# A change to a kernel

A Trainium2 kernel in raw Bass. Each change is traced through the code before it is run; then its result is given, and at the end why.

## The inputs

From the reference program:

~~~python
kernel_name = 'mk_adaln_attn_ffn_d1_seqx_r2_f6b2fd'
~~~

The reference program's inputs, by name, type and shape:

~~~text
x: float32 [8, 512, 512]
itok_B_0_30: int32 [8]
condB_zX: float32 [8]
condB_zY: float32 [8]
condB_zR: float32 [8]
L0_cond_weights: float32 [32, 512, 512]
L0_attn_time_maa_k: float32 [1, 1, 512]
L0_attn_time_maa_v: float32 [1, 1, 512]
L0_attn_time_maa_r: float32 [1, 1, 512]
L0_attn_time_maa_g: float32 [1, 1, 512]
L0_attn_time_decay: float32 [16, 1]
L0_attn_time_faaaa: float32 [16, 1]
L0_attn_Wr: float32 [512, 512]
L0_attn_Wk: float32 [512, 512]
L0_attn_Wv: float32 [512, 512]
L0_attn_Wg: float32 [512, 512]
L0_attn_Wo: float32 [512, 512]
L0_attn_ln_w: float32 [512]
L0_attn_ln_b: float32 [512]
L0_ffn_Wr: float32 [512, 8]
L0_ffn_br: float32 [8]
L0_ffn_W1: float32 [8, 512, 512]
L0_ffn_b1: float32 [8, 512]
L0_ffn_W2: float32 [8, 512, 512]
L0_ffn_b2: float32 [8, 512]
~~~

## The kernel

This version passes the check below. Parts that the changes do not touch are left out, as marked.

~~~python
from contextlib import ExitStack
import numpy as np
import concourse.bass as bass
from concourse import mybir
F32 = mybir.dt.float32
F32R = mybir.dt.float32r
I32 = mybir.dt.int32
ACT = mybir.ActivationFunctionType
ALU = mybir.AluOpType
AX = mybir.AxisListType
P = 128
B, T, D = 8, 512, 512
KT = D // P
H, N = 16, 32
G = P // N
E = 8
CAP = B * T // E
EW = D + 4
META_GATE, META_TOKEN = D, D + 1
# ... lines 20 to 23 left out
LAP_ORDER = (1, 2, 0, 3)
RING = 4
C_ID, C_TRI, C_BLK = (128 * i for i in range(3))
# ... lines 27 to 45 left out
class Step:
    def __init__(self, reg, off):
        self.reg, self.off = reg, off
    def __sub__(self, k):
        return Step(self.reg, self.off - k)
    def __add__(self, k):
        return Step(self.reg, self.off + k)
    def at(self, per, k):
        return self.reg * per + (self.off * per + k)
    def exists(self):
        return not isinstance(self.reg, int) or 0 <= self.reg + self.off < B
    def index(self):
        return self.reg + self.off
def wait(eng, sem, value):
    if isinstance(value, int) and value <= 0:
        return
    eng.wait_ge(sem, value)
def build(nc, x, subj, zxyr, wcond, maa, wproj, wo, decay_heads, decay_rows, bonus, ln_wb, router_w,
# ... lines 64 to 67 left out
    with ctx:
        def sb(name, shape, dt=F32):
            return ctx.enter_context(nc.sbuf_tensor(name, shape, dt))
        def sb_a(name, shape, dt=F32):
            return attention_memory.enter_context(nc.sbuf_tensor(name, shape, dt))
        def sb_e(name, shape, dt=F32):
            return experts_memory.enter_context(nc.sbuf_tensor(name, shape, dt))
        def sem(name):
            return ctx.enter_context(nc.semaphore(name))
        cst = sb("cst", [P, CW])
        ones = sb("ones", [P, P])
# ... lines 79 to 91 left out
        lg = sb("lg", [P, 8, KT, E])
        rs = sb("rs", [P, 12, KT])
        cnt = sb("cnt", [P, E])
        base = sb("base", [P, E])
# ... lines 96 to 108 left out
        hs = sb_a("hs", [P, KT, T + 1])
# ... lines 110 to 115 left out
        with ExitStack() as overlaid:
            wo_lo = overlaid.enter_context(nc.sbuf_tensor("wo_lo", [P, KT, D], F32R))
        rbd = sb_a("rbd", [P, KT, G, P])
        rdec = sb_a("rdec", [P, 2, KT, P])
        kdec = sb_a("kdec", [P, D])
        state = sb_a("state", [P, 2, KT, P])
        st_new = kdec
        st_old = sb_a("st_old", [P, D])
# ... lines 124 to 128 left out
        yc = sb_a("yc", [P, 2, D])
        blk_hi = sb_a("blk_hi", [P, P], F32R)
        with ExitStack() as overlaid:
            sq_lo = overlaid.enter_context(nc.sbuf_tensor("sq_lo", [P, 2, D], F32R))
        sq = sb_a("sq", [P, 2, D])
        x1h = sb_a("x1h", [P, KT + 2, D])
        du = sb_a("du", [P, KT, EW])
        rpow = sb_a("rpow", [P, KT, P])
        lv, lq = att[:, 0:2, :], att[:, 2:4, :]
# ... lines 138 to 145 stand in the diff
        attention_memory.close()
        w_raw = sb_e("w_raw", [P, 2, 2, KT, D])
        w_hi = sb_e("w_hi", [P, 2, 2, KT, D], F32R)
        sb_e("under_wo_hi", [P, KT, D])
        rows_sb = sb_e("rows_sb", [P, 2, KT * EW])
        w_lo = sb_e("w_lo", [P, 2, 2, KT, D], F32R)
# ... lines 152 to 156 left out
        res = sb_e("res", [P, 2, KT, D])
        b2_sb = sb_e("b2_sb", [P, 2, D])
        experts_memory.close()
        bank = [ctx.enter_context(nc.psum_tensor(f"bank{i}", [P, 512], F32)) for i in range(8)]
        LOW, HIGH = bank[:4], bank[4:]
        ident = cst[:, C_ID:C_ID + P]
        tri = cst[:, C_TRI:C_TRI + P]
# ... lines 164 to 173 left out
        s_init = sem("s_init")
# ... lines 175 to 178 left out
        s_proj = sem("s_proj")
        s_o = sem("s_o")
# ... lines 181 to 205 left out
        s_rex = sem("s_rex")
        s_diff = sem("s_diff")
        s_mixed = sem("s_mixed")
# ... lines 209 to 215 left out
        s_x1 = sem("s_x1")
        s_lap = sem("s_lap")
        NR = 31
        s_rt = sem("s_rt")
# ... lines 220 to 223 left out
        s_lv = sem("s_lv")
# ... lines 225 to 242 left out
        N_ZERO = 16 * (E + 2)
        N_TAB = 2 + 2 * H + 3
        n_cst, n_cst2 = 7 * 16, 5 * 16
        def used_wait(eng, b, p, tt):
            if tt < KT - 1:
                wait(eng, s_used, b.at(12, 3 * p + tt + 1))
            else:
                wait(eng, s_proj, b.at(16, 4 * p + 4))
# ... lines 251 to 261 stand in the diff
                body(Step(0, b))
            with eng.Fori(0, B - 3) as i:
                body(Step(i, 2))
            for b in range(B - 1, B + 2):
                body(Step(0, b))
        def load_weights(sp, t, e):
            n = t.index() * 2 + e
            sp.dma_start(w_raw[:, e, 0, :, :],
                         w1[bass.ds(n, 1)].rearrange("a (k p) f -> p (a k) f", p=P)).then_inc(s_we[e], 16)
            sp.dma_start(w_raw[:, e, 1, :, :],
                         w2[bass.ds(n, 1)].rearrange("a (k p) f -> p (a k) f", p=P)).then_inc(s_we[e], 16)
        def load_rows(sp, t, e):
# ... lines 274 to 276 left out
            sp.dma_start(b2_sb[:, e, :], b2[bass.ds(n, 1)].to_broadcast([P, D])).then_inc(s_ein[e], 16)
        @block.sync
        def _(sp):
# ... lines 280 to 303 left out
            sp.dma_start(zs[:], zxyr.to_broadcast([P, 3, B])).then_inc(s_cst, 16)
            sp.dma_start(lnwb[:], ln_wb).then_inc(s_cst2, 16)
            sp.dma_start(rw_sb[:], router_w.rearrange("(k p) e -> p k e", p=P)).then_inc(s_cst2, 16)
            sp.dma_start(rb_sb[:], router_b.to_broadcast([P, E])).then_inc(s_cst2, 16)
# ... lines 308 to 315 left out
            def body(b):
                if (b - 1).exists():
                    wait(sp, s_lap, (b - 2).at(20, 20))
                    wait(sp, s_lv, (b - 2).at(4, 4))
                    wait(sp, s_lq, (b - 2).at(4, 4))
                    wait(sp, s_store, (b - 2).at(16, 16))
# ... lines 322 to 327 stand in the diff
                    sp.wait_ge(s_x1, (b - 1).at(4, 4))
                    sp.dma_start(out[bass.ds((b - 1).index() * T, T)].rearrange("(p r) t -> p r t", r=KT),
                                 x1h[:, 1:KT + 1, :]).then_inc(s_store, 16)
                    for lo, hi in ((1, 113), (113, P)):
                        sp.dma_start(x1h[lo:hi, 0, :], x1h[lo - 1:hi - 1, KT, :]).then_inc(s_halo, 16)
                    for lo, hi in ((0, 112), (112, P - 1)):
                        sp.dma_start(x1h[lo:hi, KT + 1, :], x1h[lo + 1:hi + 1, 1, :]).then_inc(s_halo, 16)
                    sp.dma_start(x1h[0:1, 0, :], x1h[0:1, 2, :]).then_inc(s_halo, 16)
                    sp.dma_start(x1h[P - 1:P, KT + 1, :], x1h[P - 1:P, KT - 1, :]).then_inc(s_halo, 16)
# ... lines 337 to 339 left out
            for b in range(2):
                body(Step(0, b))
# ... lines 342 to 351 stand in the diff
                load_rows(sp, Step(0, 0), e)
            with sp.Fori(0, E // 2 - 1) as i:
                for e in range(2):
                    sp.wait_ge(s_wlo, Step(i, 0).at(4, 2 * e + 2))
                    load_weights(sp, Step(i, 1), e)
                for e in range(2):
                    sp.wait_ge(s_etr, Step(i, 0).at(8, 4 * e + 4))
                    sp.wait_ge(s_tok, Step(i, 0).at(8, 4 * e + 4))
                    sp.wait_ge(s_b2, Step(i, 0).at(8, 4 * e + 4))
                    load_rows(sp, Step(i, 1), e)
            sp.wait_ge(s_store, 16 * B)
        @block.tensor
        def _(pe):
# ... lines 365 to 374 left out
            def project(b, p, banks, free, between=None):
                pe.wait_ge(s_plo, p + 1)
                for tt in range(KT):
                    pe.wait_ge(s_mix, b.at(16, 4 * p + tt + 1))
                    j = (4 * p + tt) % RING
                    for m in range(KT):
# ... lines 381 to 388 left out
                        if tt == KT - 1:
                            ins.then_inc(s_proj, 1)
# ... lines 391 to 393 left out
                        between(tt)
            def output_product(b):
# ... lines 396 to 401 stand in the diff
                    else:
                        wait(pe, s_sd, b.at(4, 4))
                        wait(pe, s_st, b.at(5, 5))
                    for k in range(KT):
                        rows_r = slice(r * P, (r + 1) * P)
                        last = split_product(LOW[r][:], z_hi[:, k, rows_r], z_lo[:, k, rows_r], wo_hi[:, k, :],
                                             wo_lo[:, k, :], k == 0, k == KT - 1)
                    last.then_inc(s_o, 1)
            def du_transpose(b):
                if not is_last(b):
                    pe.wait_ge(s_lap, b.at(20, 20))
                    for k in range(KT):
                        if (b + 2).exists():
                            pe.wait_ge(s_pev, (b + 2).at(16, 4 * PG_ + k + 1))
# ... lines 416 to 422 stand in the diff
                    pe.wait_ge(s_lap, b.at(20, 5 * n + 5))
# ... lines 424 to 451 stand in the diff
                    if c > 0:
                        pe.wait_ge(s_mask, b.at(16, 4 * (c - 1) + g + 1))
                    elif (b - 2).exists():
# ... lines 455 to 459 left out
                    pe.matmul(HIGH[g][:], kr[:, 0, g, c * P:(c + 1) * P],
                              rbd[:, g, :, :].rearrange("p i q -> p (i q)"), start=True,
                              stop=True).then_inc(s_sc, 1)
                    if c == 0 and (b - 2).exists():
                        logits(b - 2, g)
            def bank_of_state(b, c):
                if c > 0:
                    wait(pe, s_st, b.at(5, (1, 2)[c - 1]))
                elif (b - 1).exists():
                    pe.wait_ge(s_x1, (b - 1).at(4, 3))
# ... lines 470 to 482 left out
            def bank_of_y(b, c):
                if c >= 2:
                    pe.wait_ge(s_sd, b.at(4, c - 1))
                elif (b - 2).exists():
                    pe.wait_ge(s_rt, (b - 2).at(NR, 1 if c == 0 else 12))
                elif (b - 1).exists():
                    pe.wait_ge(s_x1, (b - 1).at(4, c + 1))
# ... lines 490 to 510 left out
            def variance(b, c):
# ... lines 512 to 515 left out
                pe.matmul(LOW[c % 2][:], blk_hi[:], sq_lo[:, c % 2, :], start=False, stop=True).then_inc(s_var, 1)
            def cond_bank(b, m):
                if m > 0:
                    pe.wait_ge(s_hev, (b + 1).at(4, m))
                elif (b - 1).exists():
                    pe.wait_ge(s_x1, (b - 1).at(4, 4))
                else:
                    pe.wait_ge(s_pev, b.at(16, 4 * PR_ + 4))
            def body(b):
                if b.exists():
                    def free_v(m):
                        wait(pe, s_mask, b.at(16, 0))
                    def free_k(m):
# ... lines 529 to 531 left out
                        elif m < 2:
                            pe.wait_ge(s_sd, (b - 1).at(4, m + 3))
                        elif m == 2:
# ... lines 535 to 544 left out
                    project(b, PV_, HIGH, free_v, between)
                else:
                    if (b - 1).exists():
                        variance(b - 1, KT - 1)
# ... lines 549 to 567 stand in the diff
                        cond_bank(b, c)
                        cond_tile(b + 1, c, LOW[3])
                    scores(b, c)
# ... lines 571 to 574 left out
                    if c < KT - 1 and (b + 1).exists():
                        cond_bank(b, c)
                        cond_tile(b + 1, c, LOW[3])
                    if c == 0 and (b - 2).exists():
                        prefix(b - 2)
# ... lines 580 to 585 left out
                if is_last(b):
# ... lines 587 to 596 left out
            pe.wait_ge(s_init, 2)
# ... lines 598 to 641 left out
            pe.wait_ge(s_dev, 4 * B)
            pe.wait_ge(s_rt, NR * B)
# ... lines 644 to 649 left out
        def _(act):
            act.wait_ge(s_cst, n_cst)
            act.activation(rate_h[:, 0, :], rate_h[:, 1, :], ACT.Exp).then_inc(s_exp, 1)
            act.activation(rate_p[:, 0, :], rate_p[:, 1, :], ACT.Exp).then_inc(s_exp, 1)
# ... lines 654 to 657 left out
            act.activation(kpow[:], rate_h[:, 1, :], ACT.Exp, scale=cst[:, C_TAIL:C_TAIL + 1]).then_inc(s_exp, 1)
# ... lines 659 to 661 left out
            act.activation(wpow[:], rate_p[:, 1, :], ACT.Exp, scale=float(P)).then_inc(s_exp, 1)
            def h_evac(b, m, src):
# ... lines 664 to 666 left out
                act.activation(hs[:, m, 1:T + 1], src[:], ACT.Copy).then_inc(s_hev, 1)
# ... lines 668 to 671 left out
            def mix_high(b, t):
# ... lines 673 to 676 left out
                act.wait_ge(s_mixed, b.at(16, t + 1))
# ... lines 678 to 684 left out
            act.wait_ge(s_init, 2)
# ... lines 686 to 692 left out
            def proj_evac(b, p, banks):
                for m in range(KT):
                    act.wait_ge(s_proj, b.at(16, 4 * p + m + 1))
# ... lines 696 to 709 left out
            def lap_factor(b, n):
                if n == 0:
                    act.wait_ge(s_x1, b.at(4, 4))
                    after_attention(act, b + 1)
                if n >= 2:
# ... lines 715 to 721 stand in the diff
                for k in range(KT):
                    act.wait_ge(s_dtr, b.at(4, k + 1))
                    if k >= 2:
                        act.wait_ge(s_log, b.at(4, k - 1))
# ... lines 726 to 732 stand in the diff
                if before:
                    deviation(b - 1, KT - 1)
                if lap:
                    lap_factor(b - 2, 0)
                    lap_factor(b - 2, 1)
                if before:
                    z_high(b - 1, 1)
                if now and not before:
                    p_high(PR_)
                if now:
                    proj_evac(b, PV_, HIGH)
                    mix_high(b, 6)
                    mix_high(b, 7)
                if before:
                    affine(b - 1, KT - 2)
                elif now:
                    p_high(PG_)
                if now:
                    mix_high(b, 8)
# ... lines 752 to 757 stand in the diff
                    mix_high(b, 10)
                    mix_high(b, 11)
                if now and not before:
                    p_high(4)
                if before:
                    z_high(b - 1, 2)
                    z_high(b - 1, 3)
                if lap:
                    lap_factor(b - 2, 2)
                if now:
                    proj_evac(b, PR_, LOW)
                    mix_high(b, 12)
                    mix_high(b, 13)
                if now:
                    mix_high(b, 14)
                    mix_high(b, 15)
                if lap:
                    lap_factor(b - 2, 3)
# ... lines 776 to 791 stand in the diff
                        for w in range(2):
                            w_high(Step(0, 0), e, w)
                if b.exists():
                    for c in range(KT):
                        v_mix = c == KT - 1 and (b + 1).exists()
                        if v_mix:
                            h_evac(b + 1, c, LOW[3])
                            mix_high(b + 1, 0)
                            mix_high(b + 1, 1)
                        if c > 0 and is_last(b):
# ... lines 802 to 804 left out
                        if c > 0 and not is_last(b):
# ... lines 806 to 808 left out
                            mix_high(b + 1, 3)
                        if c == KT - 1:
# ... lines 811 to 816 stand in the diff
                            deviation(b, c - 1)
                    squares(b, KT - 1)
# ... lines 819 to 825 left out
            def squares(b, c):
# ... lines 827 to 831 left out
                act.activation(sq[:, c % 2, :], LOW[c % 2][:], ACT.Square).then_inc(s_sq, 1)
                act.activation(z_chunk(z_hi, c), LOW[c % 2][:].rearrange("p (g r q) -> p g r q", g=KT, r=KT),
                               ACT.Square).then_inc(s_sq, 1)
                act.activation(yc[:, c % 2, :], LOW[c % 2][:], ACT.Copy).then_inc(s_sq, 1)
            def deviation(b, c):
                act.wait_ge(s_var, b.at(4, c + 1))
                act.activation(sq[:, c % 2, :], LOW[c % 2][:], ACT.Sqrt, bias=eps[:], scale=1.0 / N).then_inc(s_sd, 1)
# ... lines 839 to 841 left out
            def affine(b, c):
                act.wait_ge(s_nrm, b.at(8, 2 * c + 2))
                for g in range(KT):
                    y = yc[:, c % 2, g * P:(g + 1) * P]
                    act.activation(y, y, ACT.Identity, bias=lnwb[:, 1, g:g + 1], scale=lnwb[:, 0, g:g + 1]).then_inc(s_aff, 1)
            attention_bodies(act, body)
            def e_evac(t, e):
                for k in range(KT):
                    act.wait_ge(s_etr, t.at(8, 4 * e + k + 1))
                    act.activation(xt_hi[:, k, :], LOW[k][:], ACT.Copy).then_inc(s_xhi, 1)
            def e_relu(t, e, first):
                for m in range(KT):
# ... lines 854 to 859 left out
                    act.activation(ht[:, m, :], LOW[m][:], ACT.Relu, bias=b1_col).then_inc(s_relu, 1)
                    act.activation(ht_hi[:, m, :], LOW[m][:], ACT.Relu, bias=b1_col).then_inc(s_relu, 1)
# ... lines 862 to 880 left out
        def _(dve):
            dve.memset(hs[:, :, 0:1], 0.0).then_inc(s_init, 1)
            dve.memset(ones[:], 1.0).then_inc(s_init, 1)
            dve.memset(base[:], 1.0).then_inc(s_init, 1)
            dve.memset(du[:], 0.0).then_inc(s_init, 1)
            dve.memset(eps[:], GN_EPS).then_inc(s_init, 1)
# ... lines 887 to 890 left out
            def tables():
# ... lines 892 to 895 left out
                for h in range(H):
                    d = decay[:, h // G, h % G, :]
                    dve.wait_ge(s_tab, 2 + h + 1)
                    dve.scalar_tensor_tensor(d, ident, bonus_sb[:, h:h + 1], d, ALU.mult, ALU.add).then_inc(s_tab, 1)
                n_tab = N_TAB - 3
                dve.tensor_scalar(zq[:, 0, :], zs[:, 2, :], -1.0, None, ALU.mult).then_inc(s_tab, 1)
                dve.tensor_tensor(zq[:, 1, :], zs[:, 0, :], zs[:, 1, :], ALU.add).then_inc(s_tab, 1)
                dve.wait_ge(s_tab, n_tab + 2)
                dve.scalar_tensor_tensor(zq[:, 1, :], zq[:, 1, :], -2.0, zs[:, 2, :], ALU.mult, ALU.add).then_inc(s_tab, 1)
            def mixed_tile(b, t):
# ... lines 906 to 908 left out
                dve.scalar_tensor_tensor(m, m, maa_sb[:, p, tt:tt + 1], hs[:, tt, 1:T + 1],
                                         ALU.mult, ALU.add).then_inc(s_mixed, 1)
# ... lines 911 to 918 left out
                                  ALU.subtract).then_inc(s_plo, 1)
            def laplacian(b, n):
# ... lines 921 to 927 stand in the diff
                    dve.wait_ge(s_x1, 4 * B)
                dve.tensor_tensor(lhr[:, 1:D - 1], y[:, 0:D - 2], y[:, 2:D], ALU.add).then_inc(s_lap, 1)
                dve.tensor_scalar(lhr[:, 0:D:D - 1], y[:, 1:D - 1:D - 3], 2.0, None, ALU.mult).then_inc(s_lap, 1)
                dve.wait_ge(s_lq, b.at(4, n + 1))
                dve.tensor_tensor(lqr, lqr, y, ALU.mult).then_inc(s_lap, 1)
                dve.wait_ge(s_lap, b.at(20, 5 * n + 3))
                dve.scalar_tensor_tensor(lqr, lhr, zs[:, 0, bass.ds(s, 1)], lqr, ALU.mult, ALU.add).then_inc(s_lap, 1)
                dve.wait_ge(s_lap, b.at(20, 5 * n + 4))
                dve.wait_ge(s_lv, b.at(4, n + 1))
                dve.scalar_tensor_tensor(du_of(b)[:, r, 0:D], lvr, zs[:, 1, bass.ds(s, 1)], lqr, ALU.mult,
                                         ALU.add).then_inc(s_lap, 1)
            def residual(b):
                dve.wait_ge(s_resid, b.at(16, 16))
                for r in range(KT):
                    dve.wait_ge(s_o, b.at(4, r + 1))
                    dve.tensor_tensor(x1h[:, r + 1, :], LOW[r][:], x1h[:, r + 1, :], ALU.add).then_inc(s_x1, 1)
            def bc_e(v):
                return v.unsqueeze(2).to_broadcast([P, KT, E])
            def bc_r(v):
                return v.unsqueeze(1).to_broadcast([P, KT, E])
            def router(b, part):
                n = [8 * part]
                def step(ins):
                    n[0] += 1
                    ins.then_inc(s_rt, 1)
                    return n[0]
                def after(k):
                    dve.wait_ge(s_rt, b.at(NR, k))
                L, S_, X_, EQ, CA, MK, PO, W_ = (lg[:, i, :, :] for i in range(8))
# ... lines 957 to 963 stand in the diff
                    after(a)
                    step(dve.tensor_tensor(S_, L, bc_e(mx), ALU.subtract))
                    a = step(dve.tensor_tensor(EQ, L, bc_e(mx), ALU.is_equal))
                    after(a)
                    a = step(dve.tensor_tensor(CA, EQ, bc_r(cst[:, C_PRI:C_PRI + E]), ALU.mult))
                    after(a)
                    a = step(dve.tensor_reduce(cm, CA, AX.X, ALU.max))
                    after(a)
                    a = step(dve.tensor_tensor(MK, CA, bc_e(cm), ALU.is_equal))
                    after(a)
                    a = step(dve.tensor_reduce(cnt[:], MK.rearrange("p r e -> p e r"), AX.X, ALU.add))
                    assert a == 8
                    return
                dve.wait_ge(s_rex, b.at(1, 1))
                a = step(dve.tensor_reduce(se, X_, AX.X, ALU.add))
# ... lines 979 to 987 stand in the diff
                    a = step(dve.tensor_tensor(PO[:, r, :], PO[:, r - 1, :], MK[:, r - 1, :], ALU.add))
                after(a)
                a = step(dve.tensor_tensor(W_, MK, PO, ALU.mult))
                after(a)
                a = step(dve.tensor_reduce(pn, W_, AX.X, ALU.add))
                after(a)
                a = step(dve.tensor_tensor(W_, MK, bc_r(cst[:, C_EOFF:C_EOFF + E]), ALU.mult))
                after(a)
                a = step(dve.tensor_reduce(en, W_, AX.X, ALU.add))
                after(a)
                step(dve.tensor_scalar(keep, pn, float(CAP), None, ALU.is_lt))
                a = step(dve.tensor_tensor(slot, pn, en, ALU.add))
                after(a)
                a = step(dve.tensor_tensor(slot, slot, trash[:], ALU.subtract))
                after(a)
                a = step(dve.tensor_tensor(slot, slot, keep, ALU.mult))
                after(a)
                if is_last(b):
                    dve.wait_ge(s_scat, 64 * (B - 1) + N_ZERO)
                else:
                    dve.wait_ge(s_scat, b.at(64, N_ZERO))
                a = step(dve.tensor_tensor(slot_i[:], slot, trash[:], ALU.add))
# ... lines 1010 to 1030 left out
            def state_step(b, c):
# ... lines 1032 to 1038 left out
                if c:
# ... lines 1040 to 1042 left out
                    dve.tensor_tensor(dst, st_new[:], st_old[:], ALU.add).then_inc(s_st, 1)
            def w_low(t, e, w):
                dve.wait_ge(s_whi, t.at(4, 2 * e + w + 1))
                dve.tensor_tensor(w_lo[:, e, w, :, :], w_raw[:, e, w, :, :], w_hi[:, e, w, :, :].bitcast(F32),
                                  ALU.subtract).then_inc(s_wlo, 1)
# ... lines 1048 to 1061 left out
            def body(b):
                now, before, last = b.exists(), (b - 1).exists(), (b - 2).exists()
                if last and not is_last(b - 2):
                    dve.wait_ge(s_halo, (b - 2).at(96, 96))
                    dve.wait_ge(s_scat, (b - 2).at(64, N_ZERO))
                for t in range(4, 16, 2):
                    if now:
# ... lines 1069 to 1072 left out
                    if before and t == 8:
                        z_low(b - 1, 1)
                    if before and t == 10:
                        z_low(b - 1, 2)
                        z_low(b - 1, 3)
                    if t < 8:
                        if before:
# ... lines 1080 to 1086 stand in the diff
                        tables()
                    elif now and not before and t == 12:
                        p_low(4)
                if now:
                    if before:
                        dve.wait_ge(s_o, (b - 1).at(4, 4))
# ... lines 1093 to 1112 stand in the diff
                    for i in range(G):
                        if v_mix and i == 0:
                            mixed_low(b + 1, 0)
# ... lines 1116 to 1134 left out
                        divide(b, c - 1)
                    if c == KT - 2 and (b + 1).exists():
                        mixed_tile(b + 1, 0)
# ... lines 1138 to 1143 stand in the diff
            dve.wait_ge(s_wp[PV_], 16)
            dve.tensor_reduce(vmean, wv, AX.X, ALU.add).then_inc(s_wv, 1)
            dve.wait_ge(s_wv, 1)
# ... lines 1147 to 1149 left out
            for t in (0, 2):
                mixed_tile(Step(0, 0), t)
                mixed_tile(Step(0, 0), t + 1)
                if t == 0:
                    p_low(PV_)
                mixed_low(Step(0, 0), t)
                mixed_low(Step(0, 0), t + 1)
            p_low(PK_)
            attention_bodies(dve, body)
            def tokens(t, e):
# ... lines 1160 to 1162 left out
                dve.tensor_scalar(tok_f[:, e, :], rows[:, :, META_TOKEN], 0.0, None, ALU.is_equal).then_inc(s_tok, 1)
# ... lines 1164 to 1168 left out
                dve.scalar_tensor_tensor(tok_i[:, e, :], tok_f[:, e, :], -1.0, rows[:, :, META_TOKEN], ALU.add,
                                         ALU.add).then_inc(s_tok, 1)
# ... lines 1171 to 1180 left out
            def results(t, e):
                for r in range(KT):
                    dve.wait_ge(s_down, t.at(8, 4 * e + r + 1))
                    dve.tensor_tensor(res[:, e, r, :], HIGH[r][:], b2_sb[:, e, :], ALU.add).then_inc(s_b2, 1)
# ... lines 1185 to 1207 left out
        def _(pool):
            pool.wait_ge(s_cst2, n_cst2)
            pool.wait_ge(s_exp, 2 + H + 1 + KT + 1)
            def difference(b, t):
# ... lines 1212 to 1217 left out
                elif (b - 1).exists():
                    pool.wait_ge(s_mix, b.at(16, t - 1))
                pool.tensor_tensor(mixed[t % 2][:], hs[:, t % 4, 0:T], hs[:, t % 4, 1:T + 1], ALU.subtract).then_inc(s_diff, 1)
            def vertical(b, n):
                r = LAP_ORDER[n]
                if is_last(b) and r in (1, 2):
                    pool.wait_ge(s_x1, b.at(4, r + 2))
                else:
                    pool.wait_ge(s_halo, b.at(96, 96))
                if n == 0:
                    after_attention(pool, b + 1)
                    if is_last(b):
# ... lines 1230 to 1236 stand in the diff
                    pool.wait_ge(s_log, (b - 2).at(4, 4))
                if c >= 3:
                    pool.wait_ge(s_inter, b.at(3, c - 2))
# ... lines 1240 to 1251 left out
            def store_zeros():
                pool.wait_ge(s_init, 4)
                for r in range(KT):
                    pool.wait_ge(s_xw[r], 64)
                for e in range(E):
                    pool.dma_start(slots[e * CAP:(e + 1) * CAP].rearrange("(p r) c -> p r c", r=KT), du[:]).then_inc(s_scat, 16)
                for e in range(2):
                    at = B * T + e * CAP
                    pool.dma_start(out[at:at + CAP].rearrange("(p r) c -> p r c", r=KT), du[:, :, 0:D]).then_inc(s_scat, 16)
            def scatter(b):
                pool.wait_ge(s_rt, b.at(NR, NR))
                pool.sem_inc(s_pool_on, 1)
                pool.wait_ge(s_scat, N_ZERO)
                for r in range(KT):
                    pool.indirect_dma_start(slots, bass.IndirectOffsetOnAxis(slot_i[:, r:r + 1], 0),
                                            du_of(b)[:, r, :], None).then_inc(s_scat, 16)
            def body(b):
                now, before, last = b.exists(), (b - 1).exists(), (b - 2).exists()
# ... lines 1270 to 1276 stand in the diff
                if before:
                    z_product(b - 1, 2)
                if now:
                    difference(b, 10)
                    difference(b, 11)
                if before:
                    z_product(b - 1, 3)
                if now:
                    difference(b, 12)
                    difference(b, 13)
                if lap:
                    vertical(b - 2, 2)
                if now:
                    difference(b, 14)
                    difference(b, 15)
                if lap:
# ... lines 1293 to 1311 stand in the diff
                    z_product(b, 1)
                    if (b + 1).exists():
                        difference(b + 1, 2)
                        difference(b + 1, 3)
            for t in range(KT):
                difference(Step(0, 0), t)
            attention_bodies(pool, body)
            def add_rows(t, e):
                pool.wait_ge(s_tok, t.at(8, 4 * e + 4))
                for r in range(KT):
                    pool.wait_ge(s_gate, t.at(8, 4 * e + r + 1))
                    pool.sem_inc(s_pool_on, 1)
                    pool.wait_ge(s_store, 16 * B)
                    pool.indirect_dma_start(out, bass.IndirectOffsetOnAxis(tok_i[:, e, r:r + 1], 0),
                                            res[:, e, r, :], None, compute_op=ALU.add).then_inc(s_add[e], 16)
            with pool.Fori(0, E // 2) as i:
                for e in range(2):
                    add_rows(Step(i, 0), e)
            for e in range(2):
                pool.wait_ge(s_add[e], 64 * (E // 2))
# ... lines 1332 to 1369 left out
~~~

## The check

Each version is built for the chip and then run in the instruction-level simulator with its race detector on. The run must end, and the outputs must be finite and agree with the reference within bounds. A version can fail by a data race, a semaphore race, a deadlock, NaN or inf, wrong values, a read of memory that it has not written, or a refusal by the build. The simulator fills memory that was never written with NaN and refuses most reads of bytes that still belong to an earlier tile.

## Change 1, to the kernel above

~~~diff
--- before.py
+++ after.py
@@ -138,8 +138,11 @@
         lh = rdec[:].rearrange("p c g q -> p c (g q)")
         dut = lh
         xw_flat = xw[:].rearrange("p a r t -> p (a r t)")
-        du_last = xw_flat[:, 0:KT * EW].rearrange("p (r c) -> p r c", r=KT)
-        lh_last = xw_flat[:, KT * EW:KT * EW + 2 * D].rearrange("p (n t) -> p n t", n=2)
+        du_alt = xw_flat[:, 0:KT * EW].rearrange("p (r c) -> p r c", r=KT)
+        lh_alt = xw_flat[:, KT * EW:KT * EW + 2 * D].rearrange("p (n t) -> p n t", n=2)
+        hs_flat = hs[:].rearrange("p k t -> p (k t)")
+        lv_alt = hs_flat[:, 0:2 * D].rearrange("p (n t) -> p n t", n=2)
+        lq_alt = hs_flat[:, 2 * D:4 * D].rearrange("p (n t) -> p n t", n=2)
         table_cst = yc[:, 0, 0:3 * P]
         vmean = sq[:, 0, 0:KT * H].rearrange("p (k h) -> p k h", k=KT)
         p_raw = (att[:], zt[:], x1h[:, 0:KT, :], kr[:, 1, :, :], wo_raw[:])
@@ -251,11 +254,23 @@
         def z_chunk(tile, c):
             return tile[:].rearrange("p g (r q) -> p g r q", r=KT)[:, :, :, c * (P // KT):(c + 1) * (P // KT)]
         def du_of(b):
-            return du_last if is_last(b) else du[:]
+            return du_alt if is_before_last(b) else du[:]
+        def lh_of(b):
+            return lh_alt if is_last(b) or is_before_last(b) else lh
+        def lv_of(b):
+            return lv_alt if is_before_last(b) else lv
+        def lq_of(b):
+            return lq_alt if is_before_last(b) else lq
         def is_last(b):
             return isinstance(b.reg, int) and b.reg + b.off == B - 1
+        def router_banks(b):
+            return (LOW[3], LOW[3]) if is_before_last(b) else (LOW[0], LOW[1])
+        def is_before_last(b):
+            return isinstance(b.reg, int) and b.reg + b.off == B - 2
         def after_attention(eng, b):
-            if b.exists():
+            if is_last(b):
+                eng.wait_ge(s_mixed, 16 * B)
+            elif b.exists():
                 eng.wait_ge(s_pv, b.at(16, 16))
         def attention_bodies(eng, body):
             for b in range(2):
@@ -322,6 +337,10 @@
                     sp.dma_start(x1h[:, 1:KT + 1, :],
                                  x[bass.ds((b - 1).index(), 1)].rearrange("a (p r) t -> (a p) r t", r=KT)
                                  ).then_inc(s_resid, 16)
+                if is_last(b - 1):
+                    sp.wait_ge(s_proj, 16 * B)
+                    for e in range(2):
+                        load_weights(sp, Step(0, 0), e)
                 if b.exists() and (b + 1).exists():
                     load_xw(b + 1)
                 if (b - 1).exists():
@@ -342,10 +361,6 @@
             with sp.Fori(0, B - 3) as i:
                 body(Step(i, 2))
             for b in range(B - 1, B + 2):
-                if b == B:
-                    sp.wait_ge(s_proj, 16 * B)
-                    for e in range(2):
-                        load_weights(sp, Step(0, 0), e)
                 body(Step(0, b))
             sp.wait_ge(s_scat, 64 * B + N_ZERO)
             for e in range(2):
@@ -396,6 +411,10 @@
                 pe.wait_ge(s_wo, b.at(16, 16))
                 pe.wait_ge(s_zlo, b.at(4, 4))
                 for r in range(KT):
+                    if is_last(b) and r == KT - 2:
+                        prefix(b - 1)
+                    if is_last(b) and r == KT - 1:
+                        pe.wait_ge(s_rt, (b - 1).at(NR, 12))
                     nxt = b + 1
                     if nxt.exists():
                         pe.wait_ge(s_pev, nxt.at(16, 4 * PR_ + r + 1))
@@ -416,7 +435,7 @@
                         else:
                             pe.wait_ge(s_mask, (b + 1).at(16, 16))
                         for r in range(KT):
-                            last = pe.transpose(HIGH[k][:, r * P:(r + 1) * P], du[:, r, k * P:(k + 1) * P], ident)
+                            last = pe.transpose(HIGH[k][:, r * P:(r + 1) * P], du_of(b)[:, r, k * P:(k + 1) * P], ident)
                         last.then_inc(s_dtr, 1)
                     return
                 for n, r in enumerate(LAP_ORDER):
@@ -424,28 +443,31 @@
                     for k in range(KT):
                         if n == 0:
                             pe.wait_ge(s_dev, (b - 1).at(4, k + 1))
-                        last = pe.transpose(HIGH[k][:, r * P:(r + 1) * P], du_last[:, r, k * P:(k + 1) * P], ident)
+                        last = pe.transpose(HIGH[k][:, r * P:(r + 1) * P], du[:, r, k * P:(k + 1) * P], ident)
                         if n == KT - 1:
                             last.then_inc(s_dtr, 1)
             def logits(b, k):
                 if k == 0:
-                    if (b + 1).exists():
+                    if is_before_last(b):
+                        pe.wait_ge(s_x1, b.at(4, 4))
+                    elif (b + 1).exists():
                         pe.wait_ge(s_x1, (b + 1).at(4, 1))
                     else:
                         pe.wait_ge(s_rt, (b - 1).at(NR, 12))
                     pe.wait_ge(s_cst2, n_cst2)
                 pe.wait_ge(s_dev, b.at(4, k + 1))
                 for r in range(KT):
-                    last = pe.matmul(LOW[0][:, r * E:(r + 1) * E], dut[:, k % 2, r * P:(r + 1) * P],
+                    last = pe.matmul(router_banks(b)[0][:, r * E:(r + 1) * E], dut[:, k % 2, r * P:(r + 1) * P],
                                      rw_sb[:, k, :], start=k == 0 and r == 0, stop=k == KT - 1,
                                      skip_group_check=True)
                 last.then_inc(s_log, 1)
             def prefix(b):
                 pe.wait_ge(s_rt, b.at(NR, 8))
-                if (b + 1).exists():
+                bank = router_banks(b)[1]
+                if (b + 1).exists() and not is_before_last(b):
                     pe.wait_ge(s_x1, (b + 1).at(4, 2))
-                pe.matmul(LOW[1][:, 0:E], tri, cnt[:], start=True, stop=False, skip_group_check=True)
-                pe.matmul(LOW[1][:, E:2 * E], ones[:], cnt[:], start=False, stop=True,
+                pe.matmul(bank[:, 0:E], tri, cnt[:], start=True, stop=False, skip_group_check=True)
+                pe.matmul(bank[:, E:2 * E], ones[:], cnt[:], start=False, stop=True,
                           skip_group_check=True).then_inc(s_pre, 1)
             def scores(b, c):
                 for g in range(KT):
@@ -549,19 +571,23 @@
                 if b.exists():
                     project(b, PK_, LOW, free_k)
                     project(b, PR_, LOW, free_r)
+                if is_last(b - 1):
+                    du_transpose(b - 2)
+                    for k in range(KT):
+                        logits(b - 2, k)
                 if (b - 1).exists():
                     output_product(b - 1)
+                if is_last(b - 1):
+                    du_transpose(b - 1)
                 if b.exists():
                     project(b, PG_, HIGH, free_g)
-                if (b - 2).exists() and not is_last(b - 2):
+                if b.exists() and (b - 2).exists():
                     du_transpose(b - 2)
+                if is_last(b - 2):
+                    for k in range(KT):
+                        logits(b - 2, k)
+                    prefix(b - 2)
                 if not b.exists():
-                    if (b - 2).exists():
-                        for k in range(KT):
-                            logits(b - 2, k)
-                        if is_last(b - 1):
-                            du_transpose(b - 1)
-                        prefix(b - 2)
                     return
                 for c in range(KT):
                     if c == KT - 1 and (b + 1).exists():
@@ -715,7 +741,7 @@
                     act.wait_ge(s_lap, b.at(20, 5 * (n - 2) + 5))
                 act.sem_inc(s_act_on, 1)
                 act.wait_ge(s_tab, N_TAB)
-                act.activation(lq[:, n % 2, :], x1h[:, LAP_ORDER[n] + 1, :], ACT.Identity,
+                act.activation(lq_of(b)[:, n % 2, :], x1h[:, LAP_ORDER[n] + 1, :], ACT.Identity,
                                bias=zq[:, 1, bass.ds(b.index(), 1)],
                                scale=zq[:, 0, bass.ds(b.index(), 1)]).then_inc(s_lq, 1)
             def du_evac(b):
@@ -726,7 +752,7 @@
                     act.activation(dut[:, k % 2, :], HIGH[k][:], ACT.Copy).then_inc(s_dev, 1)
             def body(b):
                 now, before, last = b.exists(), (b - 1).exists(), (b - 2).exists()
-                lap = last and not is_last(b - 2)
+                lap = last and now
                 if now:
                     mix_high(b, 4)
                     mix_high(b, 5)
@@ -752,6 +778,8 @@
                     mix_high(b, 9)
                 if now:
                     proj_evac(b, PK_, LOW)
+                if is_last(b - 1):
+                    du_evac(b - 2)
                 if before:
                     affine(b - 1, KT - 1)
                 if now:
@@ -776,16 +804,17 @@
                 if now:
                     r_spread(b, 0)
                     proj_evac(b, PG_, HIGH)
+                if last and not is_last(b - 1):
+                    du_evac(b - 2)
+                if last:
+                    act.wait_ge(s_rt, (b - 2).at(NR, 3))
+                    act.activation(lg[:, 2, :, :], lg[:, 1, :, :], ACT.Exp).then_inc(s_rex, 1)
                 if is_last(b - 1):
+                    for n in range(KT):
+                        lap_factor(b - 1, n)
+                if is_before_last(b - 1):
                     lap_factor(b - 1, 0)
                     lap_factor(b - 1, 1)
-                if last:
-                    du_evac(b - 2)
-                    if is_last(b - 1):
-                        lap_factor(b - 1, 2)
-                        lap_factor(b - 1, 3)
-                    act.wait_ge(s_rt, (b - 2).at(NR, 3))
-                    act.activation(lg[:, 2, :, :], lg[:, 1, :, :], ACT.Exp).then_inc(s_rex, 1)
                 if not now and not before:
                     act.wait_ge(s_pv, 16 * B)
                     for e in range(2):
@@ -811,6 +840,8 @@
                             z_high(b, 0)
                         if c < KT - 1:
                             r_spread(b, c + 1)
+                        if is_last(b) and 0 < c < KT - 1:
+                            lap_factor(b - 1, c + 1)
                         if c < KT - 1 and (b + 1).exists():
                             h_evac(b + 1, c, LOW[3])
                         if c > 0:
@@ -921,7 +952,7 @@
                 r = LAP_ORDER[n]
                 y = x1h[:, r + 1, :]
                 s = b.index()
-                lhr, lvr, lqr = (lh_last if is_last(b) else lh)[:, n % 2, :], lv[:, n % 2, :], lq[:, n % 2, :]
+                lhr, lvr, lqr = lh_of(b)[:, n % 2, :], lv_of(b)[:, n % 2, :], lq_of(b)[:, n % 2, :]
                 if n == 0:
                     after_attention(dve, b + 1)
                 if is_last(b) and n == 0:
@@ -957,7 +988,7 @@
                 mx, cm, se, gate, pn, en, keep, slot = (rs[:, i, :] for i in range(8))
                 if part == 0:
                     dve.wait_ge(s_log, b.at(4, 4))
-                    a = step(dve.tensor_tensor(L, LOW[0][:, 0:KT * E].rearrange("p (r e) -> p r e", r=KT),
+                    a = step(dve.tensor_tensor(L, router_banks(b)[0][:, 0:KT * E].rearrange("p (r e) -> p r e", r=KT),
                                                bc_r(rb_sb[:]), ALU.add))
                     after(a)
                     a = step(dve.tensor_reduce(mx, L, AX.X, ALU.max))
@@ -979,9 +1010,9 @@
                 after(a)
                 step(dve.reciprocal(gate, se))
                 dve.wait_ge(s_pre, b.at(1, 1))
-                step(dve.tensor_tensor(PO[:, 0, :], LOW[1][:, 0:E], base[:], ALU.add))
+                step(dve.tensor_tensor(PO[:, 0, :], router_banks(b)[1][:, 0:E], base[:], ALU.add))
                 after(11)
-                a = step(dve.tensor_tensor(base[:], LOW[1][:, E:2 * E], base[:], ALU.add))
+                a = step(dve.tensor_tensor(base[:], router_banks(b)[1][:, E:2 * E], base[:], ALU.add))
                 assert a == 12
                 for r in range(1, KT):
                     after(a)
@@ -1080,7 +1111,7 @@
                             divide(b - 1, KT - 2 if t == 4 else KT - 1)
                         elif now:
                             p_low(PR_ if t == 4 else PG_)
-                    elif last and not is_last(b - 2):
+                    elif last and now:
                         for n in ((), (0,), (1,), (2, 3))[(t - 8) // 2]:
                             laplacian(b - 2, n)
                     elif now and not before and t == 10:
@@ -1093,20 +1124,27 @@
                     else:
                         dve.wait_ge(s_wo_out, 16)
                     dve.memset(rbd[:], 0.0).then_inc(s_rz, 1)
+                if is_last(b - 1):
+                    router(b - 2, 0)
+                    router(b - 2, 1)
                 if before:
                     residual(b - 1)
+                if is_before_last(b - 1):
+                    dve.wait_ge(s_proj, 16 * B)
+                    dve.memset(du_alt[:, :, META_TOKEN + 1:EW], 0.0).then_inc(s_init, 1)
+                    laplacian(b - 1, 0)
                 if is_last(b - 1):
-                    dve.memset(du_last[:, :, META_TOKEN + 1:EW], 0.0).then_inc(s_init, 1)
                     for n in range(KT):
                         laplacian(b - 1, n)
-                if last:
+                if last and now:
                     router(b - 2, 0)
+                if is_last(b - 2):
+                    router(b - 2, 0)
+                    router(b - 2, 1)
+                    for e in range(2):
+                        for w in range(2):
+                            w_low(Step(0, 0), e, w)
                 if not now:
-                    router(b - 2, 1)
-                    if not before:
-                        for e in range(2):
-                            for w in range(2):
-                                w_low(Step(0, 0), e, w)
                     return
                 for c in range(KT):
                     v_mix = c == KT - 1 and (b + 1).exists()
@@ -1138,6 +1176,8 @@
                         mixed_tile(b + 1, 1)
                     if c == 0 and last:
                         router(b - 2, 1)
+                    if is_last(b) and c < KT - 1:
+                        laplacian(b - 1, c + 1)
                 sq_low(b, KT - 1)
             dve.wait_ge(s_cst2, n_cst2)
             wv = p_raw[PV_].rearrange("p k (h n) -> p k h n", n=N)
@@ -1230,7 +1270,7 @@
                         pool.wait_ge(s_lap, 20 * (B - 1))
                 if n >= 2:
                     pool.wait_ge(s_lap, b.at(20, 5 * (n - 2) + 5))
-                pool.tensor_tensor(lv[:, n % 2, :], x1h[:, r, :], x1h[:, r + 2, :], ALU.add).then_inc(s_lv, 1)
+                pool.tensor_tensor(lv_of(b)[:, n % 2, :], x1h[:, r, :], x1h[:, r + 2, :], ALU.add).then_inc(s_lv, 1)
             def r_decay(b, c):
                 pool.wait_ge(s_pev, b.at(16, 12))
                 if c == 1 and (b - 2).exists():
@@ -1270,7 +1310,7 @@
                 if now:
                     for t in range(4, 10):
                         difference(b, t)
-                lap = last and not is_last(b - 2)
+                lap = last and now
                 if lap:
                     vertical(b - 2, 0)
                     vertical(b - 2, 1)
@@ -1293,19 +1333,26 @@
                     vertical(b - 2, 3)
                 if now and not before:
                     store_zeros()
+                if is_before_last(b - 1):
+                    vertical(b - 1, 0)
+                    vertical(b - 1, 1)
                 if now:
                     r_decay(b, 1)
                     r_decay(b, 2)
-                if is_last(b - 1):
-                    for r in range(KT):
-                        vertical(b - 1, r)
                 if last:
                     scatter(b - 2)
+                if is_last(b - 1):
+                    for n in range(KT):
+                        vertical(b - 1, n)
                 if now:
                     state_decay(b, 1)
                     r_decay(b, 3)
+                    if is_last(b):
+                        vertical(b - 1, 2)
                     z_product(b, 0)
                     state_decay(b, 2)
+                    if is_last(b):
+                        vertical(b - 1, 3)
                     if (b + 1).exists():
                         difference(b + 1, 0)
                         difference(b + 1, 1)
~~~

### Trace

1. The hunks, in diff order.
 - Aliases: `du_alt` and `lh_alt` replace `du_last` and `lh_last` in `xw`; new `lv_alt` and `lq_alt` lie in `hs` (columns 0 to 2047 of 2052).
 - Selectors: `du_of`, `lh_of`, `lv_of`, `lq_of`, `router_banks`, `is_before_last` (batch 6). `after_attention` waits `s_mixed` 128 for batch 7.
 - SP: first expert weight loads move inside body(8), behind the waits for batch 6.
 - PE: `output_product(7)` includes `prefix(6)` and a wait on `s_rt`; `du_transpose` swaps its sources; `logits` and `prefix` use LOW[3] for batch 6; body(8) and body(9) are reordered.
 - ACT: `lq_of`; `lap = last and now`; `du_evac(6)` early in body(8); the Exp moves ahead of the new `lap_factor(6, 0)` and `(6, 1)` in body(7); factors 2 and 3 go in the chunk loop.
 - DVE: `lh_of`, `lv_of`, `lq_of`, router banks; `laplacian(6, 0)` after `residual(6)`, the other three in the chunk loop; routers reordered.
 - Pool: `lv_of`; `vertical(6, 0..1)` before `r_decay`, 2 and 3 later; `scatter` before `vertical(7, ...)`.

2. Trips. `attention_bodies` runs body(0), body(1), then `Fori(0, 5)` with `Step(i, 2)`, so batches 2 to 6, then body(7), body(8), body(9) as integers. In the loop `reg` is no integer, so both `is_last` and `is_before_last` are false. A middle trip, batch 4, runs `lap` for batch 2 and router(2) as before. The first new behaviour is in body(7), where `b - 1` is batch 6 and `b - 2` is batch 5.

3. Are `hs` and `xw` free when batch 6 takes them? `after_attention` for batch 7 gives `eng.wait_ge(s_mixed, 16 * B)`, 128. The last printed reader of `hs` is the DVE multiply-add with `hs[:, tt, 1:T + 1]`, which increments `s_mixed`; the Pool `difference` reads precede it. For `xw`, DVE executes `dve.wait_ge(s_proj, 16 * B)` before the memset of `du_alt`. All 16 projections of batch 7 consume mixes built from the `xw` product, so the reads are past. The view fits: four rows of 512 make 2048 columns, within 4*513 = 2052. This closes on the printed lines.

4. Body(7) on PE: does `s_proj` reach 128 while DVE stands there? PE runs PV, PK and PR, then `output_product(6)`, then `project(b, PG_, HIGH, free_g)`. DVE has finished its loop over t = 4..15 and `residual(6)` by then, so mixes and LOW[r] evacuations are supplied. `free_g` has its lines left out; the old order had DVE sitting in router(5, 0), which needs `du_transpose(5)` after PG, so PG does not need anything DVE does later. The wait can be met.

5. Next DVE runs `laplacian(b - 1, 0)`, batch 6, n = 0. It issues the two `s_lap` operations on `lhr`, then
 `dve.wait_ge(s_lq, b.at(4, n + 1))`.
 With b = 6 this is 24 + 1 = 25. Who gives increment 25? The only increment of `s_lq` printed is the ACT line in `lap_factor`, `.then_inc(s_lq, 1)`, four per batch. Batches 0 to 5 give 24; the earlier calls in body(7) are `lap_factor(b - 2, 0..3)`, which is batch 5. So 25 needs `lap_factor(6, 0)`.

6. Where is `lap_factor(6, 0)` on ACT? In body(7) the tail before the chunk loop is:
 `proj_evac(b, PG_, HIGH)`;
 `if last and not is_last(b - 1): du_evac(b - 2)`, which is `du_evac(5)`;
 `if last: act.wait_ge(s_rt, (b - 2).at(NR, 3))`, then the Exp with `s_rex`;
 then `if is_before_last(b - 1): lap_factor(b - 1, 0)`.
 The `s_rt` wait is for 31*5 + 3 = 158, and it stands ahead of the factor.

7. Who brings `s_rt` to 158? `s_rt` is incremented by `step` inside `router`. After router(4, 1) the count is 31*5 = 155. Increments 156, 157 and 158 are the first three steps of router(5, 0): `L`, `mx`, `S_`. On DVE in body(7) the order is
 `residual(b - 1)`;
 `if is_before_last(b - 1):` s_proj wait, memset, `laplacian(b - 1, 0)`;
 `if last and now: router(b - 2, 0)`.
 The other early router block is under `if is_last(b - 1)`, false for b - 1 = 6. Router(5, 0) is thus behind the laplacian.

8. The cycle: DVE waits `s_lq` >= 25 with 24 present; ACT would raise it but waits `s_rt` >= 158 with 155 present; DVE would raise that after its present wait. Each is an in-order stream: the Trainium skill (Architecture, The Big Picture) gives every engine its own instruction stream and program counter, joined only by semaphores, so neither can step past its wait. Can `s_rt` be raised by unseen lines? `assert a == 8` and `a == 12` tie the count to `step` calls, and NR = 31 per batch leaves none spare. ACT has no earlier route: `du_evac(5)` needs `s_dtr` and `s_log` from PE, which comes before the `s_rt` wait and can complete (the `logits(5, g)` calls are in `scores(b, c)` at c == 0, waiting only on `s_x1` of batch 6, given by `residual(6)`).

9. In the old code ACT in body(7) did `du_evac(5)` and Exp while DVE entered router(5, 0) directly after `residual(6)`; the laplacian of batch 6 belonged to body(8). The cross order is new here.

10. Remaining places, briefly. Body(8): PE issues `du_transpose(6)`, `logits(6, k)` into LOW[3] after `s_x1` 28, and `prefix(6)` at r = 2. DVE router(6, 1) waits `s_pre`, and PE waits `s_rt` step 12 before the r = 3 product into LOW[3]. ACT's Exp for batch 6 needs `s_rt` step 3 of router(6, 0), which precedes the laplacians of batch 7 on DVE, so this order is consistent. `du` is rewritten for batch 7; its scatter(5) predecessor must be complete, and body(8) DVE passes router(6, 1), whose slot step waits `s_scat` at 64*6 + N_ZERO, the full count of batches 0 to 5. That closes.

11. Moved weight loads: SP waits `s_lap`, `s_lv`, `s_lq` of batch 6 at 140, 28, 28 before them, so `lv_alt` and `lq_alt` in `hs` are finished with if `w_raw` covers `hs`. The exact offsets hang on lines left out. Scatter(7) now reads `du`; whether that lies under `w_lo` also hangs on them. Neither is reached before body(7).

12. Weighing. Two-party waiting between DVE and ACT in body(7) holds on every schedule, comes before anything in body(8), and no race is seen ahead of it. The forecast is that the kernel stops in body(7): DVE at `s_lq` 25, ACT at `s_rt` 158.

Verdict before the run: it deadlocks (chance of passing: 3 in 100).

### Result

The version failed with a data race.

~~~text
RaceCondition: Single-core race (core 0)
READ(x1h) without proper synchronization with prior op WRITE(x1h) which is DVE instruction #895, but this READ is only synchronized with DVE instructions through #892.
Prior Instruction I-5812 : DVE TensorTensor wait:S[s_o]>=26 out=[dt.float32@x1h_set+1024:[[3072, 128], [1, 512]]] in=[dt.float32@bank1_set:[[512, 128], [1, 512]], dt.float32@x1h_set+1024:[[3072, 128], [1, 512]]] op=AluOpType.add  update:S[s_x1]++1
Current Instruction I-5820 : DVE TensorTensor wait:S[s_mixed]>=128 out=[dt.float32@xw_set+2065:[[4096, 128], [1, 510]]] in=[dt.float32@x1h_set+1024:[[3072, 128], [1, 510]], dt.float32@x1h_set+1026:[[3072, 128], [1, 510]]] op=AluOpType.add  update:S[s_lap]++1
~~~

## Trying a fix

The message pairs DVE write #895, `residual(6)` adding into `x1h` row 2 and raising `s_x1` to 26, with the first `s_lap` add of `laplacian(6, 0)`, which reads that row through `LAP_ORDER[0] = 1`. Its `s_mixed` 128 wait covers DVE only through #892. The change put `laplacian(b - 1, 0)` right behind `residual(b - 1)`, but the `s_x1` wait in `laplacian` is still reserved for `is_last(b)`. A repair can give batch 6 a wait for 28. A second fault is due at the same call: steps 5 to 8 show `s_lq` 25 and `s_rt` 158 waiting on each other. Letting `router(5, 0)` precede the laplacian on DVE breaks this, matching the order that ACT already has.

~~~diff
--- before.py
+++ after.py
@@ -956,6 +956,6 @@
                 if n == 0:
                     after_attention(dve, b + 1)
-                if is_last(b) and n == 0:
-                    dve.wait_ge(s_x1, 4 * B)
+                if (is_last(b) or is_before_last(b)) and n == 0:
+                    dve.wait_ge(s_x1, b.at(4, 4))
                 dve.tensor_tensor(lhr[:, 1:D - 1], y[:, 0:D - 2], y[:, 2:D], ALU.add).then_inc(s_lap, 1)
                 dve.tensor_scalar(lhr[:, 0:D:D - 1], y[:, 1:D - 1:D - 3], 2.0, None, ALU.mult).then_inc(s_lap, 1)
@@ -1130,4 +1130,6 @@
                 if before:
                     residual(b - 1)
+                if last and now and not is_last(b - 1):
+                    router(b - 2, 0)
                 if is_before_last(b - 1):
                     dve.wait_ge(s_proj, 16 * B)
@@ -1137,6 +1139,4 @@
                     for n in range(KT):
                         laplacian(b - 1, n)
-                if last and now:
-                    router(b - 2, 0)
                 if is_last(b - 2):
                     router(b - 2, 0)
~~~

The wait for `s_x1` 28 covers all four rows of batch 6 and stays 32 for batch 7. With `router(5, 0)` first, `s_rt` reaches 158, the Exp on ACT passes, and `lap_factor(6, 0)` raises `s_lq` to 25. Each router part still runs once per batch, so `NR` holds. The remaining risk is a hidden fault in body(8), chiefly the earlier weight loads over memory whose offsets are left out, or a slot wait in the chunk loop. Chance of passing: 77 in 100.

The patched version passed the check.

The run confirms that the two mends together remove the race and that the version ends; it was not run on a chip. Neither mend was tested alone, so the deadlock is traced from the code, not shown by a run. The wait cures the fault for the check. The swap keeps every moved call but gives up starting `laplacian(6, 0)` ahead of `router(5, 0)`. By the printed lines, moving `lap_factor(6, 0)` on ACT ahead of the `s_rt` wait would break the same cycle. The sentence that the `s_mixed` 128 wait covers DVE through #892 says more than the message does: #892 is the reach of all the waits before the read, and `dve.wait_ge(s_proj, 16 * B)` is one of them.

## Why change 1 failed

By the message, the check wants a DVE read of a DVE write behind a wait or an explicit drain that covers the write. Before the change, `dve.wait_ge(s_halo, ...)` at the head of the body two batches later supplied this, since SP starts the halo copies after `s_x1`. For batch 6 that wait still comes in body(8), too late for the call that moved to body(7).

The second fault's rule is that two in-order streams must not each wait for an increment that the other issues later.

The Trainium skill (VectorE: DVE Perf Modes) says DRAIN does not make a same-engine read-after-write safe, but that one intervening DVE op removed the measured staleness. Here residuals r = 2 and 3 and the `du_alt` memset intervene, so chip harm from the race is unlikely in this instance (not run).

On a chip. Only the checker objects to this; by the code and the pages no harm to the result on a chip follows (not run).

The trace in hindsight. Step 5 went wrong. It passed over "the two `s_lap` operations on `lhr`" to reach the `s_lq` wait, without asking who wrote their input `y`. Step 9 noticed that the laplacian moved from body(8), but did not list the `s_halo` wait it left behind. Step 12's "no race is seen ahead of it" therefore rested on an unmade check.

The cycle in steps 5 to 8 follows from the code, but the failing run stopped at the race, on a read before that wait.

Step 8's "waiting only on `s_x1`" is also too narrow: `logits` waits `s_cst2` and `s_dev` too.

To carry over. When a call is moved ahead of waits that it used to follow, list those waits and check that each of its reads is still behind a wait or an explicit drain covering the write, also where the writer is on the same engine. Do this for every instruction before the first wait suspected of a deadlock.
